# A change to a kernel

A Trainium2 kernel in raw Bass. Each change is traced through the code before it is run; then its result is given, and at the end why.

## The kernel

This version passes the check below. Parts that the changes do not touch are left out, as marked.

~~~python
from contextlib import ExitStack
import numpy as np
import concourse.bass as bass
from concourse import mybir
ALU = mybir.AluOpType
ACT = mybir.ActivationFunctionType
F32 = mybir.dt.float32
BF16 = mybir.dt.bfloat16
I32 = mybir.dt.int32
U32 = mybir.dt.uint32
AX = mybir.AxisListType
ENGINE = mybir.EngineType
ds = bass.ds
N = 3125
E = 50000
D = 256
P = 125
NT = N // P
G = 5
NG = NT // G
H, HD = 4, 64
# ... lines 22 to 25 left out
STEPS = T // U
ER_T = -(-E // (EP * U)) * U
TX = T + 8 * U
REC = 8
R_SRC, R_LO, R_TYPE, R_VEC, R_DST = 0, 1, 2, 3, 6
BIG = 1.0e30
FF = 1024
NF = FF // 128
NE = 8
KEPT = max(1, N // 2) - 1
EPS = 1e-5
# ... lines 37 to 41 left out
CT = 128 // H
# ... lines 43 to 47 left out
SPLIT = (0, 320, G * P)
# ... lines 49 to 51 left out
        self.nc, self.ctx = nc, ctx
# ... lines 53 to 59 left out
class Chain:
    def __init__(self, eng, sem):
        self.eng, self.sem, self.n = eng, sem, 0
    def __call__(self, ins):
        self.n += 1
        ins.then_inc(self.sem, 1)
        self.eng.wait_ge(self.sem, self.n)
# ... lines 67 to 71 left out
        sem = Sems(nc, ctx)
# ... lines 73 to 76 left out
        block = ctx.enter_context(nc.Block())
# ... lines 78 to 91 left out
        def _(dve):
            ch = Chain(dve, s_cast)
            dve.wait_ge(s_made, 7)
            ch(dve.tensor_copy(m.iota[:, :], iota_i[:, :]))
            ch(dve.tensor_copy(m.part[:, :], part_i[:, :]))
@stage
def build_sort(nc, m, a, x_room, rows, vec, half):
    FULL, REST = E // EP, E % EP
    NE_T = ER_T
    ST = NE_T // U
    NB = 4
    BT = NE_T // NB
    PART = 14
    NH = NT + 1
    RR, RP, RK = 4, 4, 3
    STATS, NORM, QKV = 0, 14, 20
    with ExitStack() as ctx:
        sem = Sems(nc, ctx)
        def sb(name, shape, dt=F32):
            return ctx.enter_context(nc.sbuf_tensor(f"o_{name}", shape, dt))
        def ps(name, parts=128):
            return ctx.enter_context(nc.psum_tensor(f"o_{name}", [parts, 512], F32))
# ... lines 114 to 117 left out
        hi = sb("hi", [EP, NE_T])
        lo = sb("lo", [EP, NE_T])
# ... lines 120 to 123 left out
        turned = sb("turned", [BT, NB, EP])
# ... lines 125 to 136 left out
        row = [sb(f"row{r}", [EP, U * EP]) for r in range(RR)]
        row_lo = [sb(f"row_lo{r}", [EP, U * EP], BF16) for r in range(RR)]
        lo_hot_t = [sb(f"lo_hot_t{b}", [EP, U, EP]) for b in range(2)]
        junk = sb("junk", [EP, U, EP], BF16)
# ... lines 141 to 155 left out
        h_t = [sb(f"h_t{b}", [128, 2, P]) for b in range(2)]
        kv = [sb(f"kv{r}", [P, 2 * D]) for r in range(RK)]
        qf = [sb(f"qf{b}", [P, D]) for b in range(2)]
        ps_t, ps_vk, ps_q, ps_cnt = ps("ps_t"), ps("ps_vk"), ps("ps_q"), ps("ps_cnt")
        ps_base = [ps(f"ps_base{b}") for b in range(2)]
        s_dst, s_src, s_type, s_vec, s_x = [sem("o_" + n) for n in ("dst", "src", "type", "vec", "x")]
        s_w = sem("o_w")
# ... lines 163 to 175 left out
        s_sum = sem("o_sum")
        s_nt = sem("o_nt")
        s_row = [sem(f"o_row{r}") for r in range(RR)]
# ... lines 179 to 189 left out
        s_sq = sem("o_sq")
        s_norm = sem("o_norm")
# ... lines 192 to 196 left out
        s_tr = sem("o_tr")
        s_ht = sem("o_ht")
# ... lines 199 to 204 left out
        block = ctx.enter_context(nc.Block())
# ... lines 206 to 527 left out
            def normalise(j):
                dve.tensor_scalar(m.h[:, j, :], m.x[:, j, :], mean[:, j, 0:1], rstd[:, j:j + 1],
                                  ALU.subtract, ALU.mult).then_inc(s_norm, 1)
# ... lines 531 to 585 left out
        sem = Sems(nc, ctx)
        s_rec = [sem(f"s_recl{i}") for i in range(4)]
        s_src = sem("s_src")
        block = ctx.enter_context(nc.Block())
        cut = [0, TX // 4, TX // 2, 3 * TX // 4, TX]
        view = m.rec_d.rearrange("(t p) c -> p t c", p=EP)
        @block.sync
        def _(sp):
            for i in range(0, 4, 2):
                sp.dma_start(m.rec[:, cut[i]:cut[i + 1], :], view[:, cut[i]:cut[i + 1], :]).then_inc(s_rec[i], 16)
        @block.scalar
        def _(act):
            for i in range(1, 4, 2):
                act.dma_start(m.rec[:, cut[i]:cut[i + 1], :], view[:, cut[i]:cut[i + 1], :]).then_inc(s_rec[i], 16)
        @block.vector
        def _(dve):
            for i in range(4):
                dve.wait_ge(s_rec[i], 16)
            dve.tensor_copy(m.src[:, :], m.rec[:, :, R_SRC]).then_inc(s_src, 1)
# ... lines 605 to 607 left out
        sem = Sems(nc, ctx)
        s_ch = sem("s_vec")
        s_sq = sem("s_sq")
        sq = ctx.enter_context(nc.sbuf_tensor("vsq", [EP, TX, 3], F32))
        n2 = ctx.enter_context(nc.sbuf_tensor("vn2", [EP, TX], F32))
        block = ctx.enter_context(nc.Block())
        @block.scalar
        def _(act):
            act.wait_ge(s_ch, 2)
            act.activation(n2[:, :], n2[:, :], ACT.Sqrt).then_inc(s_sq, 1)
        @block.vector
        def _(dve):
            ch = Chain(dve, s_ch)
            vec = m.rec[:, :, R_VEC:R_VEC + 3]
            ch(dve.tensor_tensor(sq[:, :, :], vec, vec, ALU.mult))
            ch(dve.tensor_reduce(n2[:, :], sq[:, :, :], AX.X, ALU.add))
            dve.wait_ge(s_sq, 1)
            ch(dve.tensor_scalar(n2[:, :], n2[:, :], 1e-12, None, ALU.add))
            ch(dve.reciprocal(n2[:, :], n2[:, :]))
            ch(dve.tensor_tensor(m.unit[:, :, :], vec, n2[:, :, None].to_broadcast([EP, TX, 3]), ALU.mult))
            ch(dve.tensor_tensor(sq[:, :, :], m.unit[:, :, :], m.unit[:, :, :], ALU.mult))
            ch(dve.tensor_reduce(m.unit2[:, :], sq[:, :, :], AX.X, ALU.add))
@stage
def layer_norm(nc, m, tag, x, y, gamma=None, beta=None):
    with ExitStack() as ctx:
        sem = Sems(nc, ctx)
        st = ctx.enter_context(nc.sbuf_tensor(f"st_{tag}", [P, NT, 6], F32))
        mv = ctx.enter_context(nc.sbuf_tensor(f"mv_{tag}", [P, NT, 2], F32))
        rs = ctx.enter_context(nc.sbuf_tensor(f"rs_{tag}", [P, NT], F32))
        s_st = sem(f"s_st_{tag}")
        s_sq = sem(f"s_sq_{tag}")
        s_ch = sem(f"s_ch_{tag}")
        block = ctx.enter_context(nc.Block())
# ... lines 641 to 664 left out
        def _(act):
            act.wait_ge(s_ch, 5)
            act.activation(rs[:, :], rs[:, :], ACT.Sqrt).then_inc(s_sq, 1)
@stage
def add_all(nc, tag, pairs):
    with ExitStack() as ctx:
        s_ch = Sems(nc, ctx)(f"s_add_{tag}")
        block = ctx.enter_context(nc.Block())
        @block.vector
        def _(dve):
            ch = Chain(dve, s_ch)
            for out, x, y in pairs:
                ch(dve.tensor_tensor(out, x, y, ALU.add))
@stage
def project(nc, m, tag, prepare, weights, width, finish, keep=None, halves=2, own=0, slot0=None, between=None,
            on_sync=None):
    NW = len(weights)
    with ExitStack() as ctx:
        sem = Sems(nc, ctx)
# ... lines 684 to 686 left out
        ps_t = ctx.enter_context(nc.psum_tensor(f"ps_t_{tag}", [128, 6, 256], F32))
        ps_o = ctx.enter_context(nc.psum_tensor(f"ps_o_{tag}", [128, 6, 256], F32))
        s_prep = sem(f"s_prep_{tag}")
        s_tr = sem(f"s_tr_{tag}")
# ... lines 691 to 693 left out
        s_own = sem(f"s_own_{tag}")
        block = ctx.enter_context(nc.Block())
        if on_sync is not None:
            @block.sync
            def _(sp):
                def finished(g):
                    sp.wait_ge(s_fin, NW * g + 2 * NW + 1)
                on_sync(sp, sem, finished)
# ... lines 702 to 709 left out
            def ch(ins):
                count[0] += 1
                ins.then_inc(s_own, 1)
                dve.wait_ge(s_own, base[0] + count[0])
# ... lines 714 to 764 left out
        def _(act):
            def body(g, b):
                act.wait_ge(s_tr, g + 3)
                act.wait_ge(s_fin, NW * g + 1)
                view = ps_t[:, 0:G, :].rearrange("p u (k n) -> p u k n", k=2)[:, :, 0:halves, 0:P]
                if keep is not None:
                    for k in range(halves):
                        act.activation(keep(g, k), view[:, :, k, :], ACT.Copy)
                act.activation(rows_t[b][:, :, 0:halves, :], view, ACT.Copy).then_inc(s_evac, 1)
            groups(act, body)
            body(NG - 1, (NG - 1) % 2)
# ... lines 776 to 782 left out
def build_links(nc, m):
    W = NC * 128
    with ExitStack() as ctx:
        sem = Sems(nc, ctx)
        def sb(name, shape, dt=F32):
            return ctx.enter_context(nc.sbuf_tensor(f"k_{name}", shape, dt))
# ... lines 789 to 791 left out
        last = sb("last", [EP, H])
        turned = sb("turned", [STEPS, 2 * U * EP], BF16)
# ... lines 794 to 800 left out
        s_ch = sem("k_ch")
        s_pe = sem("k_pe")
        s_act = sem("k_act")
        s_out = sem("k_out")
        block = ctx.enter_context(nc.Block())
        marks = {}
        @block.vector
        def _(dve):
# ... lines 809 to 820 left out
            row = dt.rearrange("p c e -> p (c e)")
# ... lines 822 to 859 left out
        def _(act):
            act.wait_ge(s_pe, 1)
            act.activation(turned[:, :], ps_r[:, :], ACT.Copy).then_inc(s_act, 1)
            act.wait_ge(s_ch, marks["cut"])
            act.activation(m.cut[:, :], m.cut[:, :], ACT.Copy, scale=-BIG).then_inc(s_act, 1)
        @block.sync
        def _(sp):
            sp.wait_ge(s_act, 1)
            sp.dma_start(m.rows_d[:, :], turned[:, :]).then_inc(s_out, 16)
            sp.wait_ge(s_out, 16)
@stage
def build_attention(nc, m, room):
    W = U * EP
    HW = HD + 1
    R = 3
    with ExitStack() as ctx:
        sem = Sems(nc, ctx)
        used = [0]
        def sb(name, shape, dt=F32):
            return ctx.enter_context(nc.sbuf_tensor(f"a_{name}", shape, dt))
        def part(n):
# ... lines 881 to 890 left out
        turned, top = part(128), part(128)
        ends = part(2 * H).rearrange("p (c h) -> p c h", c=2)
        mine = part(2 * CT).rearrange("p (c t) -> p c t", c=2)
# ... lines 894 to 902 left out
        ps_q = [ctx.enter_context(nc.psum_tensor(f"a_psq{b}", [EP, U, D], F32)) for b in range(2)]
# ... lines 904 to 908 left out
        s_row = [sem(f"a_row{r}") for r in range(R)]
        s_kv = [sem(f"a_kv{r}") for r in range(R)]
        s_go = sem("a_go")
        s_ht = sem("a_ht")
# ... lines 913 to 916 left out
        s_sum = sem("a_sum")
# ... lines 918 to 923 left out
        s_ch = sem("a_ch")
        s_w = sem("a_w")
        s_fac = sem("a_fac")
        block = ctx.enter_context(nc.Block())
# ... lines 928 to 954 left out
        def _(sp):
            for s in range(STEPS):
                if s >= R:
                    sp.wait_ge(s_ht, s - R + 1)
                sp.dma_start(rowb[s % R][:, :], m.rows_d[s:s + 1, :].to_broadcast([128, 2 * W])
                             ).then_inc(s_row[s % R], 16)
# ... lines 961 to 985 left out
        def _(pe):
            def queries(s):
                b = s % 2
                pe.wait_ge(s_ht, s + 1)
                tiles = node_tiles(s, ENGINE.PE)
# ... lines 991 to 1058 left out
        def _(dve):
# ... lines 1060 to 1108 left out
            def scans(c, left, right):
                at = c * 128
# ... lines 1111 to 1121 left out
            def across(c):
                at = c * CT
# ... lines 1124 to 1163 left out
            tiles = None
            for now in range(STEPS + LAG + 2):
# ... lines 1166 to 1179 left out
                if 0 <= v < STEPS:
                    tiles = node_tiles(v, ENGINE.DVE)
# ... lines 1182 to 1198 left out
def build_geometric(nc, m):
    MW = D
    R = 4
    AHEAD = 2
    with ExitStack() as ctx:
        sem = Sems(nc, ctx)
        def sb(name, shape, dt=F32):
            return ctx.enter_context(nc.sbuf_tensor(name, shape, dt))
# ... lines 1207 to 1216 left out
        vec = [sb(f"g_vec{b}", [EP, U, 192]) for b in range(2)]
# ... lines 1218 to 1220 left out
        ps_t = ctx.enter_context(nc.psum_tensor("g_pst", [128, U, EP], F32))
        ps_h = ctx.enter_context(nc.psum_tensor("g_psh", [64, U, EP], F32))
# ... lines 1223 to 1227 left out
        s_y = sem("g_y")
        s_tr = sem("g_tr")
        s_ut = sem("g_ut")
        s_h = sem("g_h")
# ... lines 1232 to 1243 left out
        s_sum = sem("g_sum")
        block = ctx.enter_context(nc.Block())
# ... lines 1246 to 1258 left out
        def _(act):
            def turned(s, b):
                act.wait_ge(s_tr, s + 1)
                act.activation(ut[b][:, :, :], ps_t[:, :, :], ACT.Copy).then_inc(s_ut, 1)
# ... lines 1263 to 1265 left out
            def exps(s, b):
# ... lines 1267 to 1270 left out
                for u in range(U):
                    act.activation(ex[b][:, u, :], ps_o[b][:, u, 192:256], ACT.Exp, bias=nm[b][:, u:u + 1],
                                   accum_out=z[b][:, u:u + 1])
# ... lines 1274 to 1295 left out
        def _(pe):
            def turn(s, r):
                pe.wait_ge(s_y, s + 1)
                for u in range(U):
                    last = pe.transpose(ps_t[:, u, :], rows[r][:, u, 0:128], m.ident[:, :])
                last.then_inc(s_tr, 1)
# ... lines 1302 to 1340 left out
        def _(dve):
# ... lines 1342 to 1363 left out
            def step(s, r):
                b = r % 2
                last = s == STEPS
                tiles = node_tiles_of(nc, m, s - 1, ENGINE.DVE) if s else None
# ... lines 1368 to 1416 left out
def build_geometric_weights(nc, m, a):
# ... lines 1418 to 1423 left out
    with ExitStack() as ctx:
        sem = Sems(nc, ctx)
        w = ctx.enter_context(nc.sbuf_tensor("gw_w", [64, 12, 64], F32))
        wt = ctx.enter_context(nc.sbuf_tensor("gw_wt", [64, 6, 64], F32))
# ... lines 1428 to 1431 left out
        ps = [ctx.enter_context(nc.psum_tensor(f"gw_ps{i}", [64, 8, 64], F32)) for i in range(3)]
        s_in = sem("gw_in")
        s_tr = sem("gw_tr")
# ... lines 1435 to 1437 left out
        block = ctx.enter_context(nc.Block())
        LS0, LS1, T00, T11, T01, T10, U00, U11, U01, U10, LH0, LH1 = range(12)
        @block.sync
        def _(sp):
            for i, n in enumerate(names):
                sp.dma_start(w[:, i, :], a["L1_gnn_" + n]).then_inc(s_in, 16)
            sp.wait_ge(s_ev, 7)
            sp.dma_start(m.w_h[64:128, :], up[:, 0, :]).then_inc(s_mv, 16)
            sp.dma_start(m.w_o[64:128, 0:192], up[:, 1:4, :].rearrange("p c d -> p (c d)")).then_inc(s_mv, 16)
            sp.dma_start(m.w_d[64:128, 0, 64:128], m.w_d[0:64, 0, 0:64]).then_inc(s_mv, 16)
            sp.dma_start(m.w_l[64:128, :], up[:, 4, :]).then_inc(s_mv, 16)
            sp.wait_ge(s_mv, 64)
        @block.tensor
        def _(pe):
            i64 = m.ident[0:64, 0:64]
            pe.wait_ge(s_in, 16 * 12)
            for k, i in enumerate((LS0, LS1, T00, T11, T01, T10)):
                last = pe.transpose(ps[0][:, k, :], w[:, i, :], i64)
            last.then_inc(s_tr, 1)
# ... lines 1457 to 1459 left out
            last.then_inc(s_tr, 1)
# ... lines 1461 to 1465 left out
            last.then_inc(s_tr, 1)
# ... lines 1467 to 1475 left out
            last.then_inc(s_tr, 1)
        @block.vector
        def _(dve):
            dve.wait_ge(s_tr, 1)
            dve.tensor_copy(wt[:, :, :], ps[0][:, 0:6, :]).then_inc(s_ev, 1)
            dve.wait_ge(s_tr, 2)
            dve.tensor_copy(pr[:, :, :], ps[1][:, 0:4, :]).then_inc(s_ev, 1)
            dve.wait_ge(s_tr, 3)
            dve.tensor_scalar(abt[:, :, :], ps[2][:, 0:4, :], kap, None, ALU.mult).then_inc(s_ev, 1)
            dve.tensor_scalar(ab[:, :, :], ps[2][:, 4:6, :], kap, None, ALU.mult).then_inc(s_ev, 1)
            dve.memset(m.w_d[:, :, :], 0.0).then_inc(s_z, 1)
            dve.wait_ge(s_tr, 4)
# ... lines 1488 to 1494 left out
            dve.tensor_scalar(up[:, 3, :], ps[1][:, 4, :], sq3 * ctp, None, ALU.mult).then_inc(s_ev, 1)
# ... lines 1496 to 1501 left out
            dve.tensor_scalar(m.w_d[0:64, 1, 128:192], ps[1][:, 5, :], ctp, None, ALU.mult).then_inc(s_ev, 1)
@stage
def feed_forward(nc, m, tag, act_func, net, gate=None, later=None, rows=False, room=None):
    with ExitStack() as ctx:
        sem = Sems(nc, ctx)
        def sb(name, shape, dt=F32):
            return ctx.enter_context(nc.sbuf_tensor(f"{name}_{tag}", shape, dt))
        w1 = sb("w1", [128, 2, FF])
        w2 = sb("w2", [128, NF, D])
        b1 = sb("b1", [128, NF])
        b2 = sb("b2", [P, D])
        hs = sb("hs", [128, NF, G * P]) if room is None else room
        t = sb("t", [P, G, D]) if gate is not None else None
        ps_h = [ctx.enter_context(nc.psum_tensor(f"ps_h{b}_{tag}", [128, 1024], F32)) for b in range(2)]
        ps_y = ctx.enter_context(nc.psum_tensor(f"ps_y_{tag}", [128, 6, 256], F32))
        s_w = sem(f"s_w_{tag}")
        s_h = sem(f"s_h_{tag}")
        s_g = sem(f"s_g_{tag}")
        s_y = sem(f"s_y_{tag}")
        s_t = sem(f"s_t_{tag}")
        s_ch = sem(f"s_ch_{tag}")
# ... lines 1523 to 1525 left out
        block = ctx.enter_context(nc.Block())
        @block.sync
        def _(sp):
            with nc.allow_non_contiguous_dma(reason="biases down the partitions, 4 KB each"):
                sp.dma_start(w1[:, :, :], net[0].rearrange("(k p) f -> p k f", p=128)).then_inc(s_w, 16)
                sp.dma_start(b1[:, :], net[1].rearrange("(c p) -> p c", p=128)).then_inc(s_w, 16)
                sp.dma_start(w2[:, :, :], net[2].rearrange("(c p) d -> p c d", p=128)).then_inc(s_w, 16)
                sp.dma_start(b2[:, :], net[3].rearrange("(o d) -> o d", o=1).to_broadcast([P, D])).then_inc(s_w, 16)
# ... lines 1534 to 1542 left out
            def _(pool):
                on_pool(pool)
        @block.tensor
        def _(pe):
            pe.sem_inc(s_g, 2)
            pe.wait_ge(s_w, 64)
            with pe.Fori(0, NG) as n:
                for c in range(NF):
                    pe.wait_ge(s_g, n * NF + c + 1)
# ... lines 1552 to 1557 left out
                    last.then_inc(s_h, 1)
                pe.wait_ge(s_t, n + 1)
                pe.wait_ge(s_g, n * NF + NF + 2)
# ... lines 1561 to 1564 left out
                last.then_inc(s_y, 1)
        @block.scalar
        def _(act):
            act.sem_inc(s_y, 1)
            act.wait_ge(s_w, 64)
            with act.Fori(0, NG) as n:
                act.wait_ge(s_y, n + 1)
                for c in range(NF):
                    act.wait_ge(s_h, n * NF + c + 1)
                    for i in range(2):
                        last = act.activation(hs[:, c, SPLIT[i]:SPLIT[i + 1]],
                                              ps_h[c % 2][:, 512 * i:512 * i + SPLIT[i + 1] - SPLIT[i]],
                                              act_func, bias=b1[:, c:c + 1])
                    last.then_inc(s_g, 1)
        @block.vector
        def _(dve):
            dve.sem_inc(s_t, 1)
            dve.wait_ge(s_w, 64)
            with dve.Fori(0, NG) as n:
                x = m.x[:, ds(n * G, G), :]
                bias = b2[:, None, :].to_broadcast([P, G, D])
                if gate is None:
                    dve.tensor_tensor(x, x, bias, ALU.add).then_inc(s_ch, 1)
                    dve.wait_ge(s_ch, 2 * n + 1)
                    dve.wait_ge(s_y, n + 2)
                    dve.tensor_tensor(x, x, ps_y[0:P, 0:G, :], ALU.add).then_inc(s_t, 1)
                    dve.wait_ge(s_t, n + 2)
                    dve.sem_inc(s_ch, 1)
                else:
                    dve.wait_ge(s_y, n + 2)
                    dve.tensor_tensor(t[:, :, :], ps_y[0:P, 0:G, :], bias, ALU.add).then_inc(s_t, 1)
                    dve.wait_ge(s_t, n + 2)
                    dve.tensor_tensor(t[:, :, :], t[:, :, :], gate(n).to_broadcast([P, G, D]), ALU.mult
                                      ).then_inc(s_ch, 1)
                    dve.wait_ge(s_ch, 2 * n + 1)
# ... lines 1600 to 1657 stand in the diff
        sem = Sems(nc, ctx)
        def sb(name, shape, dt=F32):
            return ctx.enter_context(nc.sbuf_tensor(f"r_{name}", shape, dt))
        mx = sb("mx", [P, NT])
        p = sb("p", [P, NT, NE])
        sm = sb("sm", [P, NT])
        cmp_ = sb("cmp", [P, NT, NE])
        rank = sb("rank", [P, NT, NE])
        sel = sb("sel", [P, NT, NE])
        tot = sb("tot", [P, NT, NE])
        upto = sb("upto", [P, NT, NE])
        cnt = sb("cnt", [P, NE])
        cnt_i = sb("cnt_i", [P, 2, NE], I32)
        end = sb("end", [P, NE])
        place = sb("place", [P, NT, NE])
        passed = sb("passed", [1, ETX, NE])
        of_tile = sb("of_tile", [1, ETX])
        ps = ctx.enter_context(nc.psum_tensor("r_ps", [P, 2, 512], F32))
        s_ch = sem("r_ch")
        s_ex = sem("r_ex")
        s_pe = sem("r_pe")
        block = ctx.enter_context(nc.Block())
        shape = [P, NT, NE]
        marks = {}
        @block.scalar
        def _(act):
            act.wait_ge(s_ch, 2)
            act.activation(p[:, :, :], m.mask[:, :, :], ACT.Exp).then_inc(s_ex, 1)
        @block.vector
        def _(dve):
# ... lines 1688 to 1707 left out
            dve.wait_ge(s_pe, 1)
# ... lines 1709 to 1740 left out
        def _(pe):
            flat = sel.rearrange("p j e -> p (j e)")
            pe.wait_ge(s_ch, marks["sel"])
            pe.matmul(ps[:, 0, 0:NT * NE], m.ones[0:P, 0:P], flat, start=True, stop=True)
            pe.matmul(ps[:, 1, 0:NT * NE], m.after[0:P, 0:P], flat, start=True, stop=True).then_inc(s_pe, 1)
def send_rows(nc, m, ctx, sem):
    none = ctx.enter_context(nc.sbuf_tensor("n_none", [EP, ETX], U32))
    s_zero = sem("n_zero")
# ... lines 1749 to 1751 left out
    def on_pool(pool):
        pool.memset(none[:, :], 0).then_inc(s_zero, 1)
# ... lines 1754 to 1760 left out
    def fill(sp):
        sp.wait_ge(s_zero, 1)
        with nc.allow_non_contiguous_dma(reason="one word a row, once"):
# ... lines 1764 to 1767 left out
        with nc.allow_non_contiguous_dma(reason="one word a row, once"):
# ... lines 1769 to 1772 left out
def build_experts(nc, m, a):
    with ExitStack() as ctx:
        sem = Sems(nc, ctx)
        def sb(name, shape, dt=F32):
            return ctx.enter_context(nc.sbuf_tensor(f"e_{name}", shape, dt))
        w1, w2 = m.w1, m.w2
        flat = m.h_t.rearrange("p k n -> p (k n)")
        own = [flat[:, b * 2 * FF:(b + 1) * 2 * FF].rearrange("p (k f) -> p k f", k=2) for b in range(2)]
        b1 = sb("b1", [128, NE, NF])
        b2 = sb("b2", [128, NE, D])
# ... lines 1783 to 1787 left out
        ps_h = [ctx.enter_context(nc.psum_tensor(f"e_psh{b}", [128, NF, EP], F32)) for b in range(2)]
        ps_y = [ctx.enter_context(nc.psum_tensor(f"e_psy{b}", [EP, 512], F32)) for b in range(2)]
# ... lines 1790 to 1793 left out
        s_tr = sem("e_tr")
        s_xt = sem("e_xt")
        s_h = sem("e_h")
        s_own = sem("e_own")
        s_g = sem("e_g")
        s_y = sem("e_y")
        s_ys = sem("e_ys")
        s_out = [sem(f"e_out{b}") for b in range(2)]
        block = ctx.enter_context(nc.Block())
# ... lines 1803 to 1807 left out
        def _(sp):
            with nc.allow_non_contiguous_dma(reason="biases down the partitions"):
                sp.dma_start(b1[:, :, :], a["L1_ffn_b1p"].rearrange("e (c p) -> p e c", p=128)).then_inc(s_b, 16)
# ... lines 1811 to 1819 left out
        def _(pool):
            for t in range(ET):
                if t >= ER:
                    pool.wait_ge(s_tr, t - ER + 1)
                    pool.sem_inc(s_go, 1)
                pool.indirect_dma_start(out=rows[t % ER][:, :], out_offset=None, in_=m.h2_d[:, :],
                                        in_offset=bass.IndirectOffsetOnAxis(ap=m.rows_of[:, t:t + 1], axis=0)
                                        ).then_inc(s_x[t % ER], 16)
        @block.tensor
        def _(pe):
            def turn(t):
                r = t % ER
                pe.wait_ge(s_x[r], 16 * (t // ER) + 16)
                if t:
                    pe.wait_ge(s_xt, t)
                for k in range(2):
                    last = pe.transpose(ps_x[:, k, :], rows[r][:, k * 128:(k + 1) * 128], m.ident[:, :])
                last.then_inc(s_tr, 1)
            def layer1(t):
# ... lines 1839 to 1849 left out
            def layer2(t):
                b = t % 2
                e = expert(pe, t)
                pe.wait_ge(s_g, t + 1)
                if t >= 2:
                    pe.wait_ge(s_ys, t - 1)
                for c in range(NF):
                    last = pe.matmul(ps_y[b][:, 0:D], ht[b][:, c, :], w2[:, e, c, :], start=c == 0, stop=c == NF - 1)
                last.then_inc(s_y, 1)
# ... lines 1859 to 1870 left out
        def _(act):
            def turned(t):
                act.wait_ge(s_tr, t + 1)
                if t >= 2:
                    act.wait_ge(s_h, 2 * t - 2)
                act.activation(xt[t % 2][:, :, :], ps_x[:, 0:2, :], ACT.Copy).then_inc(s_xt, 1)
            def gelu(t):
                e = expert(act, t)
                if t >= 2:
                    act.wait_ge(s_y, t - 1)
                for c in range(NF):
                    if c % (NF // 2) == 0:
                        act.wait_ge(s_h, 2 * t + c // (NF // 2) + 1)
                    last = act.activation(ht[t % 2][:, c, :], ps_h[t % 2][:, c, :], ACT.Gelu, bias=b1[:, e, c:c + 1])
                last.then_inc(s_g, 1)
# ... lines 1886 to 1896 left out
        def _(dve):
            def choose(t):
                e = expert(dve, t)
                if t >= 2:
                    dve.wait_ge(s_h, 2 * t - 2)
                dve.tensor_copy(own[t % 2][:, :, :], w1[:, e, :, :]).then_inc(s_own, 1)
# ... lines 1903 to 1905 left out
            for t in range(ET):
# ... lines 1907 to 1910 left out
                dve.wait_ge(s_y, t + 1)
                if t >= 2:
                    dve.wait_ge(s_out[b], 16 * (t // 2))
                dve.tensor_tensor(y[b][:, :], ps_y[b][:, 0:D], b2[:, e, :], ALU.add).then_inc(s_ys, 1)
@stage
def combine_experts(nc, m):
    with ExitStack() as ctx:
        sem = Sems(nc, ctx)
# ... lines 1919 to 1922 left out
        s_y = [sem(f"c_y{u}") for u in range(G)]
        s_add = sem("c_add")
        s_done = sem("c_done")
        block = ctx.enter_context(nc.Block())
        @block.scalar
        def _(act):
            def slots(g):
                for k in range(TOP):
                    act.activation(place[k][:, :], m.place[:, ds(g * G, G), k], ACT.Copy).then_inc(s_slot, 1)
            slots(0)
            with act.Fori(1, NG) as g:
                for u in range(G):
                    act.wait_ge(s_y[u], 16 * TOP * g)
                slots(g)
        @block.gpsimd
        def _(pool):
            def gather(g):
# ... lines 1940 to 1944 left out
                for u in range(G):
                    for k in range(TOP):
                        pool.indirect_dma_start(out=y[u][k][:, :], out_offset=None, in_=m.y_d[:, :],
                                                in_offset=bass.IndirectOffsetOnAxis(ap=place[k][:, u:u + 1], axis=0)
                                                ).then_inc(s_y[u], 16)
# ... lines 1950 to 1953 left out
        def _(dve):
            with dve.Fori(0, NG) as g:
                for u in range(G):
                    dve.wait_ge(s_y[u], 16 * TOP * g + 16 * TOP)
# ... lines 1958 to 1966 left out
def move(nc, tag, loads):
    with ExitStack() as ctx:
        sem = Sems(nc, ctx)
        s = [sem(f"mv_{tag}{i}") for i in range(2)]
        block = ctx.enter_context(nc.Block())
        def issue(eng, mine, s_mine):
            for dst, src in mine:
                eng.dma_start(dst, src).then_inc(s_mine, 16)
            if mine:
                eng.wait_ge(s_mine, 16 * len(mine))
        @block.sync
        def _(sp):
            issue(sp, loads[0::2], s[0])
        @block.scalar
        def _(act):
            issue(act, loads[1::2], s[1])
def build_l0(nc, m, a, x_room, rows, vec, half):
    with ExitStack() as l0:
        def sb(name, shape, dt=F32, to=l0):
            return to.enter_context(nc.sbuf_tensor(name, shape, dt))
# ... lines 1987 to 1995 left out
            m.cut = sb("cut", [128, NC * 128 + 1], BF16, to=l1)
# ... lines 1997 to 2005 left out
        with ExitStack() as c1:
# ... lines 2007 to 2016 left out
            def fetch(sp, sem, finished):
# ... lines 2018 to 2025 left out
                sp.wait_ge(s_back, 16 * 2 * NG * len(PARTS))
                sp.wait_ge(s_x, 16 * len(PARTS))
            def normalise(dve, g, slot, ch):
                gs = ds(g * G, G)
                shape = [P, G, H, HD]
                ch(dve.tensor_tensor(hd(slot[:, :, :]), m.agg[:, gs, :, 0:HD],
                                     rd[:, gs, :, None].to_broadcast(shape), ALU.mult))
                dve.wait_ge(s_back, 16 * 2 * NG * len(PARTS))
                ch(dve.tensor_tensor(hd(tmp[:, :, :]), hd(m.v[:, gs, :]), dz[:, gs, :, None].to_broadcast(shape),
                                     ALU.mult))
                return dve.tensor_tensor(slot[:, :, :], slot[:, :, :], tmp[:, :, :], ALU.add)
            def residual(dve, g, c, ps, ch):
                ch(dve.tensor_tensor(tmp[:, :, :], ps, bo[:, None, :].to_broadcast([P, G, D]), ALU.add))
                return dve.tensor_tensor(y[:, ds(g * G, G), :], tmp[:, :, :], m.h[:, ds(g * G, G), :], ALU.add)
            project(nc, m, "wo", normalise, [wo], D, residual, own=3, on_sync=fetch)
        with ExitStack() as c1:
            gb = [sb(f"gb{i}", [P, D], to=c1) for i in range(2)]
            move(nc, "gb", [(gb[0][:, :], vec(a["L0_gnn_gamma"])), (gb[1][:, :], vec(a["L0_gnn_beta"]))])
            layer_norm(nc, m, "n1", y, m.v, gb[0], gb[1])
        add_all(nc, "l0", [(m.x[:, :, :], m.x[:, :, :], m.v[:, :, :])])
class Memory:
    pass
def build(nc, a, out):
    m = Memory()
    with ExitStack() as top:
        def sb(name, shape, dt=F32, to=top):
            return to.enter_context(nc.sbuf_tensor(name, shape, dt))
        def dram(name, shape, dt=F32):
            return nc.dram_tensor(name, shape, dt, kind="Internal").ap()
        m.rec_d = dram("rec_d", [TX * EP, REC])
        m.dst_rows_d = dram("dst_rows_d", [ER_T, EP])
        m.lo_rows_d = dram("lo_rows_d", [ER_T, EP], BF16)
        m.nt_d = dram("nt_d", [T], I32)
        m.kv_d = dram("kv_d", [N, 2 * D])
        m.n_d = dram("n_d", [N, D])
        m.rows_d = dram("rows_d", [STEPS, 2 * U * EP], BF16)
        m.h_d = dram("h_d", [N, D + 192])
# ... lines 2063 to 2069 stand in the diff
        m.after = sb("after", [128, 128])
        m.iota = sb("iota", [128, 128])
        m.part = sb("part", [128, 1])
        x_room = sb("x", [128, NT * D])
        m.x = x_room[0:P, :].rearrange("p (j d) -> p j d", d=D)
        edges = top.enter_context(ExitStack())
        m.node_tile = sb("node_tile", [1, T], I32, to=edges)
        m.rec = sb("rec", [EP, TX, REC], to=edges)
        m.src = sb("src", [EP, TX], U32, to=edges)
        rows = lambda ap: ap.rearrange("(j p) d -> p j d", p=P)
        vec = lambda ap, n=P: ap.rearrange("(o d) -> o d", o=1).to_broadcast([n, ap.shape[0]])
        half = lambda ap: ap.rearrange("(k p) n -> p k n", p=128)
        build_constants(nc, m)
        build_l0(nc, m, a, x_room, rows, vec, half)
        m.h = sb("h", [P, NT, D], to=edges)
# ... lines 2085 to 2111 stand in the diff
            m.w_o = sb("w_o", [128, 256], to=c0)
            m.w_d = sb("w_d", [128, 2, 192], to=c0)
            m.w_s = sb("w_s", [64, 64], to=c0)
            m.w_l = m.w_o[:, 192:256]
            move(nc, "w_s", [(m.w_s[:, :], a["L1_gnn_lin_scalar_w"])])
            scale_logits(nc, m)
            build_geometric_weights(nc, m, a)
            m.agg = sb("agg", [P, NT, D], to=c0)
            spun = m.agg[:, :, 0:192]
            def vectors(dve, g, slot, ch):
                ch(dve.memset(slot[:, :, 192:256], 0.0))
                return dve.tensor_copy(slot[:, :, 0:192].rearrange("p u (k c) -> p u k c", k=3),
                                       m.h[:, ds(g * G, G), 64:256].rearrange("p u (c k) -> p u k c", k=3))
            def turned_back(dve, g, c, ps, ch):
                return dve.tensor_copy(spun[:, ds(g * G, G), :].rearrange("p u (c k) -> p u k c", k=3),
                                       ps.rearrange("p u (k c) -> p u k c", k=3))
            project(nc, m, "wd", vectors, [m.w_d], 192, turned_back, own=1)
            plain, turned = rows(m.h_d[:, 0:D]), rows(m.h_d[:, D:D + 192])
            move(nc, "h", [io for p in PARTS for io in ((plain[p, :, :], m.h[p, :, :]),
                                                        (turned[p, :, :], spun[p, :, :]))])
            build_geometric(nc, m)
            add_all(nc, "l1", [(m.x[:, :, :], m.x[:, :, :], m.h[:, :, :]), (m.x[:, :, :], m.x[:, :, :], m.agg[:, :, :])])
        edges.close()
        m.mask = sb("mask1", [P, NT, NE])
        m.gate = sb("gate", [P, NT, TOP])
# ... lines 2137 to 2140 left out
        with ExitStack() as c0:
            m.h_t = sb("h_t1", [128, 2, N], to=c0)
            with ExitStack() as c1:
                m.h = sb("h1", [P, NT, D], to=c1)
                wr = sb("wr1", [128, 2, NE], to=c1)
# ... lines 2146 to 2176 left out
        block = ctx.enter_context(nc.Block())
        @block.vector
        def _(dve):
            Chain(dve, s)(dve.tensor_scalar(m.w_s[:, :], m.w_s[:, :], 0.125, None, ALU.mult))
# ... lines 2181 to 2184 left out
        block = ctx.enter_context(nc.Block())
        @block.vector
        def _(dve):
            ch = Chain(dve, s)
            ch(dve.tensor_scalar(dz[:, :, :], m.agg[:, :, :, HD], 0.0, None, ALU.is_equal))
            ch(dve.tensor_tensor(rd[:, :, :], m.agg[:, :, :, HD], dz[:, :, :], ALU.add))
            ch(dve.reciprocal(rd[:, :, :], rd[:, :, :]))
# ... lines 2192 to 2213 left out
~~~

## The check

Each version is built for the chip and then run in the instruction-level simulator with its race detector on. The run must end, and the outputs must be finite and agree with the reference within bounds. A version can fail by a data race, a semaphore race, a deadlock, NaN or inf, wrong values, a read of memory that it has not written, or a refusal by the build. The simulator fills memory that was never written with NaN and refuses most reads of bytes that still belong to an earlier tile.

## Change 1, to the kernel above

~~~diff
--- before.py
+++ after.py
@@ -1600,58 +1600,270 @@
                     dve.tensor_tensor(x, x, t[:, :, :], ALU.add).then_inc(s_ch, 1)
                     dve.wait_ge(s_ch, 2 * n + 2)
 @stage
-def build_top(nc, m):
+def build_chosen(nc, m, a):
+    UNITS = 3
+    RANKED = (3, 10, 17, 24, NT)
     with ExitStack() as ctx:
         sem = Sems(nc, ctx)
-        ps = ctx.enter_context(nc.psum_tensor("t_ps", [NT, 512], F32))
-        wt = ctx.enter_context(nc.sbuf_tensor("t_wt", [NT, P], F32))
-        row = ctx.enter_context(nc.sbuf_tensor("t_row", [P, N], F32))
-        junk = ctx.enter_context(nc.sbuf_tensor("t_junk", [P, 4, N], BF16))
-        part = ctx.enter_context(nc.sbuf_tensor("t_part", [P, NT, 4], F32))
-        rank = ctx.enter_context(nc.sbuf_tensor("t_rank", [P, NT], F32))
-        s_pe = sem("t_pe")
-        s_wt = sem("t_wt")
-        s_d = sem("t_d")
-        s_r = sem("t_r")
-        s_part = sem("t_part")
-        s_ch = sem("t_ch")
+        def sb(name, shape, dt=F32):
+            return ctx.enter_context(nc.sbuf_tensor(f"d_{name}", shape, dt))
+        def ps(name, banks):
+            return ctx.enter_context(nc.psum_tensor(f"d_{name}", [128, 512 * banks], F32))
+        w1 = sb("w1", [128, 2, FF])
+        w2 = sb("w2", [128, NF, D])
+        b1 = sb("b1", [128, NF])
+        b2 = sb("b2", [P, D])
+        wr = sb("wr", [128, 2])
+        wr_all = sb("wr_all", [128, 2, P])
+        br = sb("br", [P, 1])
+        st = sb("st", [P, NT, 6])
+        mv = sb("mv", [P, NT])
+        rs = sb("rs", [P, NT])
+        h_t = sb("h_t", [128, 2, N])
+        hs = sb("hs", [128, NF, G * P])
+        row = sb("row", [P, N])
+        junk = sb("junk", [P, 4, N], BF16)
+        own = sb("own", [P, G, P])
+        w = sb("w", [P, NT])
+        part = sb("part", [P, NT, 4])
+        rank = sb("rank", [P, NT])
+        ps_h = [ps(f"psh{b}", 2) for b in range(2)]
+        ps_y = [ps(f"psy{b}", 1) for b in range(2)]
+        ps_t = ps("pst", 1)
+        ps_w = ps("psw", 1)
+        s_wr = sem("d_wr")
+        s_in = sem("d_in")
+        s_zero = sem("d_zero")
+        s_st = sem("d_st")
+        s_ch = sem("d_ch")
+        s_sq = sem("d_sq")
+        s_norm = sem("d_norm")
+        s_sum = sem("d_sum")
+        s_all = sem("d_all")
+        s_tr = sem("d_tr")
+        s_ht = sem("d_ht")
+        s_wmm = sem("d_wmm")
+        s_row = sem("d_row")
+        s_own = sem("d_own")
+        s_w = sem("d_w")
+        s_h = sem("d_h")
+        s_g = sem("d_g")
+        s_y = sem("d_y")
+        s_e = sem("d_e")
+        s_part = sem("d_part")
+        s_gate = sem("d_gate")
         block = ctx.enter_context(nc.Block())
+        banks = (ps_t, *ps_y)
+        SPANS = ((0, G), (G, NT))
+        STEPS_LN = 8
+        def tiles(g, i):
+            return range(g * G + 2 * i, g * G + min(2 * i + 2, G))
+        @block.sync
+        def _(sp):
+            with nc.allow_non_contiguous_dma(reason="a few hundred words, once"):
+                sp.dma_start(wr[:, :], a["L0_ffn_wr"].rearrange("(k p) o -> p (k o)", p=128)).then_inc(s_wr, 16)
+                sp.dma_start(br[:, :], a["L0_ffn_br"].rearrange("(o d) -> o d", o=1).to_broadcast([P, 1])
+                             ).then_inc(s_wr, 16)
+                sp.dma_start(w1[:, :, :], a["L0_ffn_w1"].rearrange("(k p) f -> p k f", p=128)).then_inc(s_in, 16)
+                sp.dma_start(b1[:, :], a["L0_ffn_b1"].rearrange("(c p) -> p c", p=128)).then_inc(s_in, 16)
+                sp.dma_start(w2[:, :, :], a["L0_ffn_w2"].rearrange("(c p) d -> p c d", p=128)).then_inc(s_in, 16)
+                sp.dma_start(b2[:, :], a["L0_ffn_b2"].rearrange("(o d) -> o d", o=1).to_broadcast([P, D])
+                             ).then_inc(s_in, 16)
         @block.tensor
         def _(pe):
-            pe.transpose(ps[:, 0:P], m.w[:, :], m.ident[0:P, 0:P]).then_inc(s_pe, 1)
-        @block.sync
-        def _(sp):
-            sp.wait_ge(s_wt, 1)
-            sp.dma_start(m.wrow_d.rearrange("(j p) -> j p", p=P), wt[:, :]).then_inc(s_d, 16)
-            sp.wait_ge(s_d, 16)
-            sp.dma_start(row[:, :], m.wrow_d.rearrange("(o n) -> o n", o=1).to_broadcast([P, N])).then_inc(s_r, 16)
+            def turn(g, i):
+                q = UNITS * g + i
+                pe.wait_ge(s_norm, tiles(g, i)[-1] + 1)
+                if q >= 3:
+                    pe.wait_ge(s_ht, q - 2)
+                for n, j in enumerate(tiles(g, i)):
+                    for k in range(2):
+                        at = (2 * n + k) * 128
+                        last = pe.transpose(banks[q % 3][:, at:at + P], m.h[:, j, k * 128:(k + 1) * 128],
+                                            m.ident[0:P, 0:P])
+                last.then_inc(s_tr, 1)
+            def weigh(g, i):
+                n = 2 * g + i
+                pe.wait_ge(s_ht, UNITS * g + UNITS)
+                if n == 0:
+                    pe.wait_ge(s_all, 1)
+                else:
+                    pe.wait_ge(s_row, n)
+                lo, hi = g * G * P + SPLIT[i], g * G * P + SPLIT[i + 1]
+                for k in range(2):
+                    last = pe.matmul(ps_w[0:P, 0:hi - lo], wr_all[:, k, :], h_t[:, k, lo:hi], start=k == 0, stop=k == 1)
+                last.then_inc(s_wmm, 1)
+            def layer1(g):
+                if g == 0:
+                    pe.wait_ge(s_in, 64)
+                for c in range(NF):
+                    n = g * NF + c
+                    if n >= 2:
+                        pe.wait_ge(s_g, n - 1)
+                    for i in range(2):
+                        lo, hi = g * G * P + SPLIT[i], g * G * P + SPLIT[i + 1]
+                        for k in range(2):
+                            last = pe.matmul(ps_h[c % 2][:, 512 * i:512 * i + hi - lo], w1[:, k, c * 128:(c + 1) * 128],
+                                             h_t[:, k, lo:hi], start=k == 0, stop=k == 1)
+                    last.then_inc(s_h, 1)
+            def layer2(g, i):
+                q = UNITS * g + i
+                if q == 0:
+                    pe.wait_ge(s_ht, UNITS * NG)
+                if q >= 2:
+                    pe.wait_ge(s_e, q - 1)
+                for n, j in enumerate(tiles(g, i)):
+                    u = j - g * G
+                    for c in range(NF):
+                        if u == 0:
+                            pe.wait_ge(s_g, g * NF + c + 1)
+                        last = pe.matmul(ps_y[q % 2][0:P, n * D:(n + 1) * D], hs[:, c, u * P:(u + 1) * P], w2[:, c, :],
+                                         start=c == 0, stop=c == NF - 1)
+                last.then_inc(s_y, 1)
+            for g in range(NG):
+                for i in range(UNITS):
+                    turn(g, i)
+                for i in range(2):
+                    weigh(g, i)
+                if g == 0:
+                    layer1(0)
+            for g in range(NG):
+                if g:
+                    layer1(g)
+                for i in range(UNITS):
+                    layer2(g, i)
+        @block.scalar
+        def _(act):
+            def root(n):
+                lo, hi = SPANS[n]
+                act.wait_ge(s_ch, STEPS_LN * n + 5)
+                act.activation(rs[:, lo:hi], rs[:, lo:hi], ACT.Sqrt).then_inc(s_sq, 1)
+            def turned(g, i):
+                q, js = UNITS * g + i, tiles(g, i)
+                act.wait_ge(s_tr, q + 1)
+                view = banks[q % 3][:, 0:len(js) * 256].rearrange("p (j k c) -> p j k c", k=2, c=128)
+                act.activation(h_t[:, :, js[0] * P:(js[-1] + 1) * P].rearrange("p k (j c) -> p j k c", c=P),
+                               view[:, :, :, 0:P], ACT.Copy).then_inc(s_ht, 1)
+            def weighed(g, i):
+                act.wait_ge(s_wmm, 2 * g + i + 1)
+                lo, hi = g * G * P + SPLIT[i], g * G * P + SPLIT[i + 1]
+                act.activation(row[:, lo:hi], ps_w[0:P, 0:hi - lo], ACT.Identity, bias=br[:, 0:1]).then_inc(s_row, 1)
+            def gelu(g, c):
+                if g and c == 0:
+                    act.wait_ge(s_y, UNITS * g)
+                act.wait_ge(s_h, g * NF + c + 1)
+                for i in range(2):
+                    last = act.activation(hs[:, c, SPLIT[i]:SPLIT[i + 1]],
+                                          ps_h[c % 2][:, 512 * i:512 * i + SPLIT[i + 1] - SPLIT[i]],
+                                          ACT.Gelu_apprx_tanh, bias=b1[:, c:c + 1])
+                last.then_inc(s_g, 1)
+            act.wait_ge(s_wr, 32)
+            act.activation(wr_all[:, :, :], wr[:, :, None].to_broadcast([128, 2, P]), ACT.Copy).then_inc(s_all, 1)
+            root(0)
+            act.wait_ge(s_in, 64)
+            for g in range(NG):
+                for i in range(UNITS):
+                    turned(g, i)
+                for i in range(2):
+                    weighed(g, i)
+                if g == 0:
+                    for c in range(NF):
+                        if c == 3:
+                            root(1)
+                        gelu(0, c)
+            for g in range(1, NG):
+                for c in range(NF):
+                    gelu(g, c)
         @block.vector
         def _(dve):
-            dve.wait_ge(s_pe, 1)
-            dve.tensor_copy(wt[:, :], ps[:, 0:P]).then_inc(s_wt, 1)
-            dve.memset(part[:, :, :], 0.0).then_inc(s_part, 1)
-            dve.wait_ge(s_part, 1)
-            dve.wait_ge(s_r, 16)
-            for j in range(NT):
-                a, b = j * P, (j + 1) * P
-                mine = m.w[:, j:j + 1]
-                dve.wait_ge(s_part, j + 1)
+            def normalise(n):
+                lo, hi = SPANS[n]
+                js = slice(lo, hi)
+                for j in range(lo, hi):
+                    dve.bn_stats(st[:, j, :], m.x[:, j, :]).then_inc(s_st, 1)
+                dve.wait_ge(s_st, hi)
+                ch = Chain(dve, s_ch)
+                ch.n = STEPS_LN * n
+                ch(dve.tensor_tensor(mv[:, js], st[:, js, 1], st[:, js, 4], ALU.subtract))
+                ch(dve.tensor_tensor(mv[:, js], mv[:, js], mv[:, js], ALU.mult))
+                ch(dve.tensor_tensor(rs[:, js], st[:, js, 2], st[:, js, 5], ALU.add))
+                ch(dve.tensor_scalar(rs[:, js], rs[:, js], 1.0 / D, EPS, ALU.mult, ALU.add))
+                ch(dve.scalar_tensor_tensor(rs[:, js], mv[:, js], 0.25, rs[:, js], ALU.mult, ALU.add))
+                ch(dve.tensor_tensor(mv[:, js], st[:, js, 1], st[:, js, 4], ALU.add))
+                ch(dve.tensor_scalar(mv[:, js], mv[:, js], 0.5, None, ALU.mult))
+                dve.wait_ge(s_sq, n + 1)
+                ch(dve.reciprocal(rs[:, js], rs[:, js]))
+                assert ch.n == STEPS_LN * (n + 1)
+                for j in range(lo, hi):
+                    dve.tensor_scalar(m.h[:, j, :], m.x[:, j, :], mv[:, j:j + 1], rs[:, j:j + 1],
+                                      ALU.subtract, ALU.mult).then_inc(s_norm, 1)
+            def own_weights(g):
+                js = slice(g * G, (g + 1) * G)
+                dve.wait_ge(s_row, 2 * g + 2)
+                if g:
+                    dve.wait_ge(s_w, g)
+                dve.tensor_tensor(own[:, :, :], row[:, g * G * P:(g + 1) * G * P].rearrange("p (u n) -> p u n", u=G),
+                                  m.ident[0:P, None, 0:P].to_broadcast([P, G, P]), ALU.mult).then_inc(s_own, 1)
+                dve.wait_ge(s_own, g + 1)
+                dve.tensor_reduce(w[:, js], own[:, :, :], AX.X, ALU.add).then_inc(s_w, 1)
+            def order(j):
+                lo, hi = j * P, (j + 1) * P
+                mine = w[:, j:j + 1]
+                dve.wait_ge(s_part, j)
                 if j:
-                    dve.tensor_scalar(junk[:, 0, 0:a], row[:, 0:a], mine, None, ALU.is_ge, ALU.add,
+                    dve.tensor_scalar(junk[:, 0, 0:lo], row[:, 0:lo], mine, None, ALU.is_ge, ALU.add,
                                       accum_out=part[:, j, 0:1])
                 if j < NT - 1:
-                    dve.tensor_scalar(junk[:, 1, b:N], row[:, b:N], mine, None, ALU.is_gt, ALU.add,
+                    dve.tensor_scalar(junk[:, 1, hi:N], row[:, hi:N], mine, None, ALU.is_gt, ALU.add,
                                       accum_out=part[:, j, 1:2])
-                dve.tensor_scalar(junk[:, 2, a:b], row[:, a:b], mine, None, ALU.is_gt, ALU.add,
+                dve.tensor_scalar(junk[:, 2, lo:hi], row[:, lo:hi], mine, None, ALU.is_gt, ALU.add,
                                   accum_out=part[:, j, 2:3])
-                dve.scalar_tensor_tensor(junk[:, 3, 0:P], row[:, a:b], mine,
-                                         m.before[0:P, 0:P], ALU.is_equal, ALU.mult, accum_out=part[:, j, 3:4]
-                                         ).then_inc(s_part, 1)
-            dve.wait_ge(s_part, NT + 1)
-            ch = Chain(dve, s_ch)
-            ch(dve.tensor_reduce(rank[:, :], part[:, :, :], AX.X, ALU.add))
-            ch(dve.tensor_scalar(rank[:, :], rank[:, :], float(KEPT), None, ALU.is_lt))
-            ch(dve.tensor_tensor(m.w[:, :], m.w[:, :], rank[:, :], ALU.mult))
+                dve.scalar_tensor_tensor(junk[:, 3, 0:P], row[:, lo:hi], mine, m.before[0:P, 0:P],
+                                         ALU.is_equal, ALU.mult, accum_out=part[:, j, 3:4]).then_inc(s_part, 1)
+            def gates():
+                ch = Chain(dve, s_gate)
+                dve.wait_ge(s_part, NT)
+                ch(dve.tensor_reduce(rank[:, :], part[:, :, :], AX.X, ALU.add))
+                ch(dve.tensor_scalar(rank[:, :], rank[:, :], float(KEPT), None, ALU.is_lt))
+                ch(dve.tensor_tensor(w[:, :], w[:, :], rank[:, :], ALU.mult))
+            def biased(g, i):
+                q, js = UNITS * g + i, tiles(g, i)
+                if q == 0:
+                    dve.wait_ge(s_tr, UNITS * NG)
+                dve.wait_ge(s_y, q + 1)
+                dve.tensor_tensor(m.h[:, js[0]:js[-1] + 1, :],
+                                  ps_y[q % 2][0:P, 0:len(js) * D].rearrange("p (j d) -> p j d", d=D),
+                                  b2[:, None, :].to_broadcast([P, len(js), D]), ALU.add).then_inc(s_e, 1)
+            def gated(j):
+                dve.wait_ge(s_e, UNITS * (j // G) + j % G // 2 + 1)
+                dve.scalar_tensor_tensor(m.x[:, j, :], m.h[:, j, :], w[:, j:j + 1], m.x[:, j, :], ALU.mult, ALU.add)
+            dve.memset(part[:, :, :], 0.0).then_inc(s_zero, 1)
+            for n in range(2):
+                normalise(n)
+            dve.wait_ge(s_norm, NT)
+            dve.tensor_tensor(m.x[:, :, :], m.x[:, :, :], m.h[:, :, :], ALU.add).then_inc(s_sum, 1)
+            for g in range(NG):
+                own_weights(g)
+            dve.wait_ge(s_w, NG)
+            dve.wait_ge(s_zero, 1)
+            dve.wait_ge(s_sum, 1)
+            dve.wait_ge(s_in, 64)
+            done = 0
+            for g in range(NG):
+                per = RANKED[g] - done
+                for i in range(UNITS):
+                    upto = NT if g == NG - 1 else min(RANKED[g], done + (per - UNITS + 1 if i == 0 else 1))
+                    for j in range(done, max(upto, done)):
+                        order(j)
+                        done = j + 1
+                    if g == NG - 1 and i == 0:
+                        gates()
+                        for j in range(G * (NG - 1)):
+                            gated(j)
+                    biased(g, i)
+            assert done == NT
+            for j in range(G * (NG - 1), NT):
+                gated(j)
 @stage
 def build_router(nc, m):
     with ExitStack() as ctx:
@@ -2063,7 +2275,6 @@
         m.h2_d = dram("h2_d", [N, D])
         m.list_d = dram("list_d", [ETX * EP, 1], U32)
         m.y_d = dram("y_d", [ET * EP, D])
-        m.wrow_d = dram("wrow_d", [N])
         m.ident = sb("ident", [128, 128])
         m.ones = sb("ones", [128, 128])
         m.before = sb("before", [128, 128])
@@ -2085,27 +2296,7 @@
         m.unit = sb("unit", [EP, TX, 3], to=edges)
         m.unit2 = sb("unit2", [EP, TX], to=edges)
         build_unit(nc, m)
-        layer_norm(nc, m, "n2", m.x, m.h)
-        with ExitStack() as c0:
-            m.h_t = sb("h_t0", [128, 2, N], to=c0)
-            m.w = sb("w", [P, NT], to=c0)
-            with ExitStack() as c1:
-                wr = sb("wr", [128, 2, 1], to=c1)
-                br = sb("br", [P, 1], to=c1)
-                with nc.allow_non_contiguous_dma(reason="256 words, once"):
-                    move(nc, "wr", [(wr[:, :, :], half(a["L0_ffn_wr"])), (br[:, :], vec(a["L0_ffn_br"]))])
-                def copy_rows(dve, g, slot, ch):
-                    return dve.tensor_copy(slot[:, :, :], m.h[:, ds(g * G, G), :])
-                def keep(g, k):
-                    return m.h_t[:, k, ds(g * G * P, G * P)].rearrange("p (u n) -> p u n", u=G)
-                def take_w(dve, g, c, ps, ch):
-                    return dve.tensor_scalar(m.w[:, ds(g * G, G)], ps[:, :, 0], br[:, 0:1], None, ALU.add)
-                project(nc, m, "wr", copy_rows, [wr], 1, take_w, keep=keep)
-            build_top(nc, m)
-            add_all(nc, "f0", [(m.x[:, :, :], m.x[:, :, :], m.h[:, :, :])])
-            feed_forward(nc, m, "f0", ACT.Gelu_apprx_tanh,
-                         [a["L0_ffn_w1"], a["L0_ffn_b1"], a["L0_ffn_w2"], a["L0_ffn_b2"]],
-                         gate=lambda g: m.w[:, ds(g * G, G), None])
+        build_chosen(nc, m, a)
         layer_norm(nc, m, "n3", m.x, m.h)
         with ExitStack() as c0:
             m.w_h = sb("w_h", [128, 64], to=c0)
~~~

### Trace

1. Inventory, in diff order.
   - `build_top` goes, with its PSUM tile, its DRAM round trip through `m.wrow_d` and its five SBUF tiles.
   - `build_chosen` arrives: 18 SBUF tiles, PSUM `ps_h` (2×2 banks), `ps_y` (2×1), `ps_t`, `ps_w`, and 21 semaphores. It fuses layer norm, transposes, router weight, ranking, the FFN and the gated add.
   - `wrow_d` is dropped.
   - The calls to `layer_norm` n2, `move` wr, `project` wr, `build_top`, `add_all` f0 and `feed_forward` f0 become one call.

2. Space. PSUM: 4+2+1+1 = 8 banks, exactly all eight. SBUF bytes per partition: w1 8192, w2 8192, b1 32, b2 1024, wr/wr_all/br 1012, st/mv/rs 800, h_t 25000, hs 20000, row 12500, junk 25000, own 2500, w/part/rank 600, giving 104852. That leaves about 108000 of the roughly 208 KiB for residents. x and h take 51200 and the constants about 2.6 KB. The edge tables depend on `TX`, whose base `T` is not printed. At a few hundred columns they take about 25 KB, so there is ample slack.

3. DMA inputs. `s_wr` gets two DMAs and ACT waits 32. `s_in` gets four; PE, ACT and DVE each wait 64 before w1/w2, b1 and b2 are read. The wr load uses `"(k p) o -> p (k o)"` with o=1. Merging k with a size-1 axis gives [128,2] at step 128, which describes the right bytes; whether the builder accepts the merge is not visible, though a unit axis puts no constraint on the stride.

4. Layer norm. n=0: bn_stats for tiles 0..4, `wait_ge(s_st, 5)`, then a chain from 0. `root(0)` waits 5, exactly after the scalar_tensor_tensor that finishes var+eps in `rs`. Steps 6 and 7 touch only `mv`. Reciprocal waits `s_sq` 1 and is chain step 8. n=1: `ch.n` starts at 8 and `root(1)` waits 13. The variance is (M2a+M2b)/D + 0.25·(difference of means)², correct for two halves if fields 2 and 5 hold count times variance. The older stage's lines are left out, but it also takes six words per tile and waits for step 5.

5. Can `root(1)` deadlock? ACT reaches it after gelu(0,2), which needs `s_h` 3. PE reaches layer1(0) after turn(0,·) and weigh(0,·), needing from DVE only `s_norm` 5. For c=2, PE waits `s_g` 1. DVE meanwhile reaches chain value 13 without needing `s_sq` 2. ACT then passes, and PE at c=5 waits `s_g` 4, which follows. No cycle.

6. Transposes. q=0,1,2 use ps_t, psy0, psy1. q=3 waits `s_ht` 1, the evacuation of q=0; q=14 waits 12, that of q=11. Unit i=2 has one tile. Four blocks at 128-column spacing fill at most 512 columns, and the view reads only `0:P` of each, so no unwritten column is read. The output of `turned` is [128, j, 2, 125] on both sides.

7. Router weight. weigh(0,0) waits `s_ht` 3 and `s_all` 1. n=1 waits `s_row` 1, and n=9 waits `s_row` 9, so `ps_w` is free each time. Widths are 320 and 305. `wr_all` has 125 equal columns, so every partition of `row` receives the weights plus `br`. `own_weights` waits `s_row` 2g+2, multiplies by the identity and sums, giving row[p, tile·125+p] exactly because the other terms are zero. `own` is reused only after `s_w` g. Thus `is_equal` still compares identical numbers.

8. Layer 1 and gelu. n=2 waits `s_g` 1 (buffer 0 read), n=39 waits 38. Since NF is even, c%2 equals n%2. `hs` is single: gelu(1,0) waits `s_y` 3, all of layer2(0,·), which precede layer1(1) in PE's program. PE at n=10 waits `s_g` 9, i.e. gelu(1,0), whose condition is already supplied. The last group waits `s_y` 12.

9. Layer 2. Are psy0 and psy1 still holding transposes? q=0 waits `s_ht` 15, after every evacuation. q=2 waits `s_e` 1 and q=14 waits 13, each matching biased(q−2). Two accumulation groups share a bank, but n=0 closes before n=1 starts. The Trainium skill's PSUM page says a first matmul clears only the bits, not the data, so the finished 256 columns survive.

10. Ranking loop. g=0: per=3, upto 1,2,3. g=1: per=7, upto 8,9,10. g=2 ends at 17, g=3 at 24, and g=4 orders tile 24 at i=0. `order(j)` waits `s_part` j; the count starts at 0 because the memset now uses `s_zero`, which is waited before any order. For j=0 column 0, and for j=24 column 1, the zero remains. `gates()` waits `s_part` 25 and runs after all orders, so `w` is not overwritten while still needed for comparison.

11. `m.h` and `m.x` reuse. biased overwrites `m.h`. Its readers are PE transposes, closed by `dve.wait_ge(s_tr, UNITS * NG)` = 15, and the residual add, closed by `s_sum` 1. The add itself follows `s_norm` 25. gated(19) waits 3·3+2+1 = 12, the increment of biased(3,2). gated(20) waits 13, gated(24) waits 15. The result is (x+h) + w·(y+b2), as before.

12. The `gated` instructions carry no increment. Could the following `layer_norm` read x early? Within this stage nothing else reads them. At the stage's end the `Block` closes; the printed `m.src` copy likewise ends a block with no wait after it, though it has an increment. Exit synchronisation must therefore carry completion in either case; its code is not printed, so a small residue remains.

13. Operand legality. biased has one PSUM tensor input; gelu and Identity read PSUM on ACT with [P,1] bias; GpSimd is unused. Every semaphore has one producing engine or one DMA group awaited in full. Names shared between tensor and semaphore (such as `d_row`, `d_w`) resemble the existing `o_row{r}` pair. Printed code does not read the removed `m.w` or `m.wrow_d`.

14. Weighing. No fault follows from the printed lines. The riskiest new access is biased writing `m.h`, closed by the waits on `s_tr` 15 and `s_sum`; next is psy reuse, closed by `s_ht` 15. Residual doubts are the unit-axis rearrange and block exit. The forecast is that the version should pass.

Verdict before the run: it passes the check (chance of passing: 87 in 100).

### Result

The version passed the check. It also gave the right result on a Trainium2 chip.

## Why change 1 passed

A near version deadlocked:

~~~text
DeadlockException: Deadlock detected!
simulate(): machine quiescent with 40 timeline(s) still parked — deadlock:
  core 0 I-31145: parked on SemWait { wait: SyncWait { sync_type: semaphore, id: 120, ant_name: Some("d_e"), wait_mode: sem_ge_imm, wait_value: Some(13), wait_reg: None }, receive_overhead_ns: 29 }
  core 0 I-31600: parked on SemWait { wait: SyncWait { sync_type: semaphore, id: 121, ant_name: Some("d_part"), wait_mode: sem_ge_imm, wait_value: Some(25), wait_reg: None }, receive_overhead_ns: 7 }
[cut]
~~~

From that version to this one:

~~~diff
--- before.py
+++ after.py
@@ -1853,5 +1853,5 @@
                 per = RANKED[g] - done
                 for i in range(UNITS):
-                    upto = min(RANKED[g], done + (per - UNITS + 1 if i == 0 else 1))
+                    upto = NT if g == NG - 1 else min(RANKED[g], done + (per - UNITS + 1 if i == 0 else 1))
                     for j in range(done, max(upto, done)):
                         order(j)
~~~

The place most easily broken is DVE's last group. `gates()` waits `s_part` at `NT` = 25 and is issued at `i == 0`, before `biased(4, 0)`. All 25 `order` calls must therefore stand before it. The line that ensures this is `upto = NT if g == NG - 1 else min(...)`.

At `g == 4`, `done` is 24 and `per` is 1. The passing line gives `upto` = 25, so `order(24)` brings `s_part` to 25.

The near version computes min(25, 24 + (1 - 3 + 1)) = 23, so it orders nothing at `i == 0`. `s_part` stays at 24, which fits the message's park on `d_part` 25. The later trips that would order tile 24 stand behind that wait on the same engine.

`biased(4, 0)` is then never issued and `s_e` stays at 12. PE's `layer2(4, 2)`, q = 14, waits q - 1 = 13, the other printed park, on `d_e`. The rule comes from the code: an increment placed after its own wait in one engine's program cannot meet it. The engine names behind the two instruction ids are inferred from the semaphores and values. The rest of the parked list is cut.

The reuse of `m.h` is also closed, by `s_tr` 15 and `s_sum` 1.

The trace in hindsight. Step 10 decided it: it ran the ranking loop to "g=4 orders tile 24 at i=0" and placed `gates()`, waiting 25, after that order. It did not point out that the `min(...)` form would give 23 there, and step 14 ranked other accesses as riskiest.

Step 2 rested on a guessed size for the edge tables, step 4 on the field meaning of the statistics, and step 12 on unprinted block-exit code. The simulator pass and the correct chip result settle, for this kernel, that space suffices, that the unit-axis rearrange is accepted and that the variance is right. They show no harm from the `gated` instructions without increments, but do not show what the block exit emits.

To carry over. When a change spreads work over the trips of a loop and a full-count wait sits inside one trip, compute the split for the last, short group and check that every increment is issued before that wait on the same engine.
